# A change to a kernel

A Trainium2 kernel in Tile. Each change is traced through the code before it is run; then its result is given, and at the end why.

## The inputs

From the reference program:

~~~python
kernel_name = 'mk_macaron_d4_jaxref_r8_82cc13'
~~~

The reference program's inputs, by name, type and shape:

~~~text
L0_attn_x: float32 [2, 512, 256]
L0_attn_q_w: float32 [256, 256]
L0_attn_k_w: float32 [256, 256]
L0_attn_v_w: float32 [256, 256]
L0_attn_g_w: float32 [256, 256]
L0_attn_out_w: float32 [256, 256]
L0_attn_fc1_w: float32 [256, 1024]
L0_attn_fc1_b: float32 [1024]
L0_attn_fc2_w: float32 [1024, 256]
L0_attn_fc2_b: float32 [256]
L0_attn_retn_norm_w: float32 [256]
L0_attn_final_norm_w: float32 [256]
L0_ffn_wg_router: float32 [32, 256]
L0_ffn_w_gate: float32 [32, 256, 176]
L0_ffn_w_up: float32 [32, 256, 176]
L0_ffn_w_down: float32 [32, 176, 256]
L0_ffn_ws_gate: float32 [256, 352]
L0_ffn_ws_up: float32 [256, 352]
L0_ffn_ws_down: float32 [352, 256]
L1_attn_Wq: float32 [256, 256]
L1_attn_bq: float32 [256]
L1_attn_Wk: float32 [256, 256]
L1_attn_bk: float32 [256]
L1_attn_Wv: float32 [256, 256]
L1_attn_bv: float32 [256]
L1_attn_Wo: float32 [256, 256]
L1_attn_bo: float32 [256]
L1_attn_Wi: float32 [256, 1]
L1_attn_bi: float32 [1]
L1_ffn_weight: float32 [256, 256]
L1_ffn_bias: float32 [256]
L2_attn_W_in: float32 [256, 1288]
L2_attn_conv_w: float32 [768, 4]
L2_attn_conv_b: float32 [768]
L2_attn_dt_bias: float32 [8]
L2_attn_A_log: float32 [8]
L2_attn_D_param: float32 [8]
L2_attn_norm_w: float32 [512]
L2_attn_W_out: float32 [512, 256]
L2_ffn_wg: float32 [256, 8]
L2_ffn_W: float32 [8, 256, 256]
L2_ffn_b: float32 [8, 256]
L3_attn_in_proj_w: float32 [256, 8512]
L3_attn_conv_w: float32 [4352, 4]
L3_attn_conv_b: float32 [4352]
L3_attn_dt_bias: float32 [64]
L3_attn_A_log: float32 [64]
L3_attn_D_param: float32 [64]
L3_attn_norm_w: float32 [4096]
L3_attn_out_proj_w: float32 [4096, 256]
L3_ffn_gate_w: float32 [8, 256]
L3_ffn_w1: float32 [8, 256, 176]
L3_ffn_w2: float32 [8, 176, 256]
L3_ffn_w3: float32 [8, 256, 176]
L3_ffn_sw1: float32 [256, 176]
L3_ffn_sw2: float32 [176, 256]
L3_ffn_sw3: float32 [256, 176]
~~~

## The kernel

This version passes the check below. Parts that the changes do not touch are left out, as marked.

~~~python
from contextlib import ExitStack, contextmanager, nullcontext
from itertools import groupby
import numpy as np
import concourse.bass as bass
import concourse.tile as tile
from concourse import mybir
F32 = mybir.dt.float32
AF = mybir.ActivationFunctionType
ALU = mybir.AluOpType
AX = mybir.AxisListType
I32 = mybir.dt.int32
PSUM = bass.MemoryType.PSUM
DRAM = bass.MemoryType.DRAM
P = 128
B, S, D = 2, 512, 256
T = B * S
NC = T // P
CB = S // P
KD = D // P
EPS = 1e-5
NH, DH = 16, 16
# ... lines 22 to 38 left out
    at, out = 0, []
# ... lines 40 to 62 left out
class Net:
# ... lines 64 to 66 left out
        self.wpool = ctx.enter_context(tc.tile_pool(name="weights", bufs=5))
# ... lines 68 to 75 left out
        cst = self.keep.tile([P, n], F32, name="cst")
        nc.scalar.dma_start(cst, a["cst"])
        self.c = {k: cst[:, at : at + w] for k, (at, w) in _CST.items()}
        self.ident = self.c["ident"]
        self.ones = self.c["le"][:, P : 2 * P]
        self.eps = self.keep.tile([P, 1], F32, name="eps")
        nc.vector.memset(self.eps, EPS)
    def w(self, name):
        return self.wpool.tile([P, WCOLS], F32, tag="w", name=name)
    def row(self, name, n=D, pool=None):
        t = (pool or self.keep).tile([P, n], F32, name="row_" + name)
        self.nc.gpsimd.dma_start(t, self.a[name].partition_broadcast(P))
        return t
    def col(self, name, n):
        t = self.keep.tile([P, n // P], F32, name="col_" + name)
        self.nc.gpsimd.dma_start(t, self.a[name].rearrange("(m p) -> p m", p=P))
        return t
    def evac(self, out, in_):
        self.turn ^= 1
        if self.turn:
# ... lines 96 to 101 stand in the diff
    def transpose_tokens(self, src, dst, psum):
        for half in range(B):
            for k in range(KD):
                ps = psum.tile([P, S], F32, tag="mm", name="ps_tr")
                for j in range(CB):
                    self.nc.tensor.transpose(
                        ps[:, j * P : (j + 1) * P], src[:, half * CB + j, k * P : (k + 1) * P], self.ident
                    )
                self.evac(dst[:, k, half * S : (half + 1) * S], ps)
    def layernorm(self, pool):
        nc = self.nc
        xn = pool.tile([P, NC, D], F32, name="xn")
        st = pool.tile([P, NC, 6], F32, name="ln_st")
        mv = pool.tile([P, NC, 2], F32, name="ln_mv")
        rstd = pool.tile([P, NC], F32, name="ln_rstd")
        for c in range(NC):
            nc.vector.bn_stats(st[:, c, :], self.x[:, c, :])
            nc.vector.bn_aggr(mv[:, c, :], st[:, c, :])
        self.rsqrt(rstd, mv[:, :, 1])
        for c in range(NC):
# ... lines 122 to 125 left out
    def layernorm_T(self, es, psum):
        xT = es.enter_context(self.tc.tile_pool(name="xT", bufs=1)).tile([P, KD, T], F32, name="xT")
        with self.tc.tile_pool(name="ln", bufs=1) as p:
# ... lines 129 to 138 left out
    def topk(self, pool, s, e, k):
# ... lines 140 to 147 left out
        thr = m8[:, :, k - 1 : k].to_broadcast([P, NC, e])
# ... lines 149 to 154 left out
        nc.vector.tensor_tensor(cum, cum, need.unsqueeze(2).to_broadcast([P, NC, e]), ALU.is_le)
# ... lines 156 to 191 left out
    def shared_unit(self, work, psA, psM, xT, blocks, half, scale):
        nc = self.nc
        cols = slice(half * S, (half + 1) * S)
        acc = [psA.tile([P, 2, D], F32, tag="acc", name=f"acc{i}") for i in range(2)]
        def front(gv, uv, bw):
# ... lines 197 to 203 left out
            nc.scalar.activation(s[:bw], pg[:bw], AF.Silu)
            nc.vector.scalar_tensor_tensor(h[:bw], s[:bw], scale, pu[:bw], ALU.mult, ALU.mult)
            return h
        def back(h, dv, bw, first, last):
            for tc_ in range(CB):
                nc.tensor.matmul(
                    acc[tc_ // 2][:, tc_ % 2, :],
# ... lines 211 to 213 left out
                    stop=last,
# ... lines 215 to 217 left out
        for n, (gv, uv, dv, bw) in enumerate(blocks):
            h = front(gv, uv, bw)
            if pending is not None:
                back(*pending)
            pending = (h, dv, bw, n == 0, n == len(blocks) - 1)
        back(*pending)
        for i in range(2):
            c0 = half * CB + 2 * i
            nc.vector.tensor_tensor(self.x[:, c0 : c0 + 2, :], self.x[:, c0 : c0 + 2, :], acc[i], ALU.add)
    def comb_transposed(self, pool, psum, comb, groups):
        ct = pool.tile([8, groups, T], F32, name="combT")
        for g in range(groups):
            for half in range(B):
# ... lines 231 to 235 left out
                self.evac(ct[:, g, half * S : (half + 1) * S], ps)
        return ct
    def slot_lists(self, sb, tp, psM, mask, e, n, cap, r):
# ... lines 239 to 242 left out
        GE = P // HI
        NG = e // GE
# ... lines 245 to 256 left out
        nc.vector.tensor_tensor(row, row, first.unsqueeze(2).to_broadcast([P, NC, e]), ALU.add)
# ... lines 258 to 272 left out
        ld = tp.tile([P, NG, LO], F32, name="sl_ld")
        for g in range(NG):
# ... lines 275 to 277 left out
            for out, w, i in ((oh, HI, 0), (ol, LO, 1)):
                nc.vector.tensor_tensor(
                    out,
                    hl[:, i, :, ge].unsqueeze(3).to_broadcast([P, NC, GE, w]),
                    jr[:, :w].unsqueeze(1).unsqueeze(1).to_broadcast([P, NC, GE, w]),
                    ALU.is_equal,
                )
            nc.vector.tensor_tensor(oh, oh, row[:, :, ge].unsqueeze(3).to_broadcast([P, NC, GE, HI]), ALU.mult)
# ... lines 286 to 289 left out
            nc.vector.tensor_tensor(t, ps, diag.unsqueeze(2).to_broadcast([P, GE, LO]), ALU.mult)
            nc.vector.tensor_reduce(ld[:, g, :], t.rearrange("p e l -> p l e"), AX.X, ALU.add)
        nt = e * n // P
        ldr = self.dram.tile([NG, P, LO], F32, name="sl_dram")
# ... lines 294 to 305 left out
    def experts_sparse(self, ew, ps, xes, table, rows, lists, w, ex, f, tiles, per):
# ... lines 307 to 310 left out
        last = rows.shape[0] - 1
# ... lines 312 to 339 left out
        def hidden(n, e, xe, xeT, wgu, nt):
            h = ew.tile([P, nt, f], F32, name=f"he{n % 2}")
            for i in range(nt):
# ... lines 343 to 348 left out
                nc.scalar.activation(s, pg[:, 0, :], AF.Silu)
# ... lines 350 to 361 left out
        def down_(n, e, js, hT, wd):
# ... lines 363 to 371 left out
            for i, j in enumerate(js):
                put_rows = nc.gpsimd.indirect_dma_start(
# ... lines 374 to 377 left out
                    bounds_check=last,
                    oob_is_err=False,
                )
                for other in self.puts:
                    self.tc.declare_no_dep(put_rows.ins, other.ins, reason="no two slots have one row")
# ... lines 383 to 386 left out
        st, held = {}, {}
# ... lines 388 to 408 left out
    def moe(self, pre, names, E, F, K, FS, PER, tiles, cap, r, scores, scale):
# ... lines 410 to 412 left out
        with ExitStack() as es:
# ... lines 414 to 419 left out
            if cap < T:
                zero = lists.tile([P, D], F32, name="zero")
                nc.vector.memset(zero, 0.0)
                for c in range(NC):
                    nc.gpsimd.dma_start(rv[c, :, :K, :], zero.unsqueeze(1).to_broadcast([P, K, D]))
# ... lines 425 to 427 left out
            with ExitStack() as fs:
                psA = fs.enter_context(tc.tile_pool(name="f0a", bufs=2, space=PSUM))
# ... lines 430 to 434 left out
                with tc.tile_pool(name="ln", bufs=1) as lp:
# ... lines 436 to 449 left out
                nc.vector.tensor_tensor(s, s, m.unsqueeze(2).to_broadcast([P, NC, E]), ALU.mult)
# ... lines 451 to 463 left out
            with tc.tile_pool(name="f0y", bufs=3) as yp:
                for c in range(NC):
                    y = yp.tile([P, K, D], F32, tag="y8", name="y8")
                    nc.sync.dma_start(y, rv[c, :, :K, :])
                    xc = self.x[:, c, :]
# ... lines 469 to 472 left out
                    for i in range(n):
                        nc.vector.tensor_tensor(xc, xc, y[:, i], ALU.add)
    def l0_ffn(self):
        nc = self.nc
        E, K = 32, 6
        def softmax(s, m):
            mb = m.unsqueeze(2).to_broadcast([P, NC, E])
            nc.vector.tensor_reduce(m, s, AX.X, ALU.max)
            nc.vector.tensor_tensor(s, s, mb, ALU.subtract)
            nc.scalar.activation(s, s, AF.Exp)
# ... lines 483 to 487 left out
    @contextmanager
    def l3_weights(self):
        self.mixer_constants("L3_attn_", 64)
        yield
# ... lines 492 to 496 left out
    def l0_attn(self):
# ... lines 498 to 500 left out
        NQ = P // HQ
        NG = NH // NQ
        assert NQ == NG
        with ExitStack() as es:
            sb = es.enter_context(tc.tile_pool(name="a0", bufs=1))
            wk = es.enter_context(tc.tile_pool(name="a0w", bufs=2))
# ... lines 507 to 519 left out
            nw, fw = self.col(pre + "retn_norm_w", D), self.col(pre + "final_norm_w", D)
# ... lines 521 to 551 left out
            for i in range(3):
                kvs.append(sb.tile([P, NG, P], F32, name=f"kv{i}"))
                nc.gpsimd.memset(kvs[i], 0.0)
            S_ = [dict() for _ in range(NC)]
            def norm(c):
                hn = wk.tile([P, D], F32, tag="hn", name="hn")
# ... lines 558 to 560 left out
                nc.scalar.activation(
                    h0[:, c, :], self.x[:, c, :], AF.Identity, bias=nb[:, c : c + 1], scale=rstd[:, c : c + 1]
# ... lines 563 to 566 left out
                hT = wk.tile([P, KD, P], F32, tag="hT", name="hT")
                for k in range(KD):
                    nc.scalar.mul(hT[:, k, :], pt[:, k, :], nw[:, k : k + 1])
                S_[c]["hT"] = hT
            def project(c):
                cc, hT = c % CB, S_[c].pop("hT")
                pq = psM.tile([P, 2 * D], F32, tag="mm", name="pq")
                for k in range(KD):
                    nc.tensor.matmul(pq, hT[:, k, :], w1[:, k, 0:2, :], start=(k == 0), stop=(k == KD - 1))
                pv = psM.tile([P, 2, D], F32, tag="mm", name="pv")
                for k in range(KD):
                    nc.tensor.matmul(pv, hT[:, k, :], w1[:, k, 2:4, :], start=(k == 0), stop=(k == KD - 1))
                raw = wk.tile([P, 2 * D], F32, tag="raw", name="raw")
                nc.scalar.copy(raw, pq)
                t1 = wk.tile([P, 2 * D], F32, tag="t1", name="t1")
                t2 = wk.tile([P, 2 * D], F32, tag="t2", name="t2")
                raw2 = raw.rearrange("p (n two) -> p n two", two=2)
                sn2 = tab[:, cc, 1, :].rearrange("p (n two) -> p n two", two=2)
                t22 = t2.rearrange("p (n two) -> p n two", two=2)
                for i in range(2):
                    nc.gpsimd.tensor_tensor(t22[:, :, i], raw2[:, :, 1 - i], sn2[:, :, i], ALU.mult)
                nc.vector.tensor_tensor(t1, pq, tab[:, cc, 0, :], ALU.mult)
                t = ts[c % 2]
                nc.vector.tensor_tensor(
                    t.rearrange("p s h d -> p (s h) d")[:, :, 0:DH],
                    t1.rearrange("p (h d) -> p h d", d=DH),
                    t2.rearrange("p (h d) -> p h d", d=DH),
                    ALU.add,
                )
                va = vas[c % 4]
                nc.scalar.copy(va[:, :, 0:DH], pv[:, 0, :].rearrange("p (h d) -> p h d", h=NH))
                sg = wk.tile([P, D], F32, tag="sg", name="sg", bufs=5)
                nc.scalar.activation(sg, pv[:, 1, :], AF.Silu)
                S_[c].update(t=t, va=va, sg=sg)
            def turn(c):
                cc, t, va = c % CB, S_[c].pop("t"), S_[c]["va"]
                for n, name in ((1, "kT"), (0, "qT")):
                    pt = psM.tile([P, NG, P], F32, tag="mm", name="pt_" + name)
                    for g in range(NG):
# ... lines 606 to 608 left out
                    S_[c][name] = wk.tile([P, NG, P], F32, tag=name, name=name)
                    nc.scalar.copy(S_[c][name], pt)
                if cc < CB - 1:
                    kv, old = kvs[c % 3], kvs[(c - 1) % 3]
                    pk = psM.tile([P, NG, P], F32, tag="mm", name="pkv")
                    for g in range(NG):
# ... lines 615 to 627 left out
            def scores(c):
                s = S_[c]
                qT, kT = s["qT"], s.pop("kT")
                ps = [psS.tile([P, NG, P], F32, tag=f"s{r}", name=f"ps_s{r}") for r in range(NQ)]
                for g in range(NG):
# ... lines 633 to 636 left out
                for r in range(NQ):
                    sT = wk.tile([P, NG, P], F32, tag=f"sT{r}", name=f"sT{r}", bufs=1)
                    nc.vector.tensor_tensor(
                        sT, ps[r], self.c["le"][:, :P].unsqueeze(1).to_broadcast([P, NG, P]), ALU.mult
                    )
                    s["sT"].append(sT)
            def values(c):
                s = S_[c]
                cc, va, sT, qT = c % CB, s.pop("va"), s.pop("sT"), s.pop("qT")
                po = psS.tile([P, NG, P], F32, tag="o", name="po")
                for g in range(NG):
# ... lines 648 to 656 left out
                if cc > 0:
                    for g in range(NG):
# ... lines 659 to 666 left out
                s["oT"] = wk.tile([P, NG, P], F32, tag="oT", name="oT")
                nc.scalar.copy(s["oT"], po)
            def gate(c):
                s = S_[c]
                oT, sg = s.pop("oT"), s.pop("sg")
                pt = psM.tile([P, NG, P], F32, tag="mm", name="pt_o")
                for g in range(NG):
                    nc.tensor.transpose(pt[:, g, :], oT[:, g, :], self.ident)
                p3 = pt.rearrange("p g (h d) -> p (g h) d", d=HQ)
                den = wk.tile([P, NH], F32, tag="den", name="den")
                ss = wk.tile([P, NH], F32, tag="ss", name="ss")
                sq = wk.tile([P, NH, DH], F32, tag="sq", name="sq")
                od = wk.tile([P, NH, DH], F32, tag="od", name="od")
                nc.scalar.activation(sq, p3[:, :, 0:DH], AF.Square)
                nc.scalar.activation(den, p3[:, :, DH], AF.Abs)
                nc.vector.tensor_scalar(den, den, 1.0, None, ALU.max)
                nc.vector.reciprocal(den, den)
                nc.vector.tensor_tensor(
                    od, p3[:, :, 0:DH], sg.rearrange("p (h d) -> p h d", d=DH), ALU.mult
                )
                nc.vector.tensor_reduce(ss, sq, AX.X, ALU.add)
                nc.vector.tensor_tensor(ss, ss, den, ALU.mult)
                nc.vector.tensor_tensor(ss, ss, den, ALU.mult)
                nc.vector.tensor_scalar(ss, ss, 1.0 / DH, EPS, ALU.mult, ALU.add)
                nc.gpsimd.tensor_tensor(ss, ss, half, ALU.pow)
                nc.gpsimd.tensor_tensor(ss, ss, den, ALU.mult)
                nc.gpsimd.tensor_tensor(od, od, ss.unsqueeze(2).to_broadcast([P, NH, DH]), ALU.mult)
                s["od"] = od.rearrange("p h d -> p (h d)")
            def turn_back(c):
                od = S_[c].pop("od")
# ... lines 697 to 699 left out
                S_[c]["odT"] = wk.tile([P, KD, P], F32, tag="odT", name="odT")
                nc.scalar.copy(S_[c]["odT"], pt)
            ssq = sb.tile([P, NC], F32, name="ssq")
            def out(c):
                odT = S_[c].pop("odT")
# ... lines 705 to 707 left out
                xc, hc = self.x[:, c, :], h0[:, c, :]
                nc.vector.tensor_tensor(hc, hc, pw, ALU.add)
                sq = wk.tile([P, D], F32, tag="hn", name="hsq")
                nc.scalar.activation(sq, hc, AF.Square, accum_out=ssq[:, c : c + 1])
                nc.gpsimd.tensor_tensor(xc, xc, fb2, ALU.add)
                nc.gpsimd.tensor_tensor(xc, xc, hc, ALU.add)
            mT, gTs = {}, {}
            def mlp_in(b):
# ... lines 716 to 718 left out
                mT[b] = wk.tile([P, KD, S], F32, tag="mT", name="mT")
                hm = [wk.tile([P, D], F32, tag=f"hm{cc}", name=f"hm{cc}", bufs=1) for cc in range(CB)]
# ... lines 721 to 723 left out
                for k in range(KD):
# ... lines 725 to 727 left out
                    nc.scalar.mul(mT[b][:, k, :], pt.rearrange("p c t -> p (c t)"), fw[:, k : k + 1])
            def mlp_up(b, fs):
                if b not in gTs:
                    gTs[b] = wk.tile([P, NF, S], F32, tag="gT", name="gT", bufs=1)
                for f in fs:
# ... lines 733 to 737 left out
                    nc.scalar.activation(gTs[b][:, f, :], pf, AF.Gelu_apprx_tanh, bias=fb1[:, f : f + 1])
# ... lines 739 to 741 left out
                    py = psS.tile([P, D], F32, tag=f"s{cc % 4}", name="py")
# ... lines 743 to 748 left out
            for s in range(NC + 4):
# ... lines 750 to 753 left out
                if s < NC:
                    project(s)
# ... lines 756 to 768 left out
                if 0 <= s - 2 < NC:
                    gate(s - 2)
# ... lines 771 to 774 left out
    @contextmanager
    def l1_weights(self):
        nc, tc = self.nc, self.tc
        with tc.tile_pool(name="f1keep", bufs=1) as keep:
            self.bwT = keep.tile([P, KD, D], F32, name="bwT")
            self.hb = self.row("L1_ffn_bias", pool=keep)
            with tc.tile_pool(name="f1p", bufs=1) as sb, tc.tile_pool(name="f1pm", bufs=2, space=PSUM) as psM:
# ... lines 782 to 798 left out
            yield
    def l1_ffn(self):
        nc, tc = self.nc, self.tc
        with ExitStack() as es:
            psM = es.enter_context(tc.tile_pool(name="f1m", bufs=8, space=PSUM))
            xT = self.layernorm_T(es, psM)
            nc.vector.tensor_tensor(self.x, self.x, self.hb.unsqueeze(1).to_broadcast([P, NC, D]), ALU.add)
# ... lines 806 to 812 left out
    def l1_attn(self):
# ... lines 814 to 819 left out
        with ExitStack() as es:
# ... lines 821 to 830 left out
            before = sb.tile([P, CB, S], F32, name="before")
# ... lines 832 to 838 left out
            nc.vector.tensor_tensor(self.x, self.x, bo.unsqueeze(1).to_broadcast([P, NC, D]), ALU.add)
# ... lines 840 to 857 left out
            for b in range(B):
                bs = slice(b * CB, (b + 1) * CB)
                pb = psM.tile([P, S], F32, tag="mm", name="pb")
                for cc in range(CB):
                    c = b * CB + cc
                    nc.tensor.transpose(
                        pb[:, cc * P : (cc + 1) * P], imp[:, c : c + 1].to_broadcast([P, P]), self.ident
# ... lines 865 to 903 left out
            for b in range(B):
# ... lines 905 to 937 left out
                for m in range(KD):
                    nc.vector.scalar_tensor_tensor(kT[:, m, :], pk[:, m, :], bk[:, m : m + 1], used, ALU.add, ALU.mult)
                    nc.gpsimd.tensor_tensor(
                        kb[:, m],
                        kT[:, m, :].unsqueeze(1).to_broadcast([P, GH, P]),
                        self.c["hm"].unsqueeze(2).to_broadcast([P, GH, P]),
# ... lines 944 to 958 left out
            NQ = NH // Q
# ... lines 960 to 963 left out
            def scores(n):
# ... lines 965 to 973 left out
                nc.vector.tensor_tensor(p, ps, m.unsqueeze(2).to_broadcast([P, Q, P]), ALU.subtract)
                nc.scalar.activation(p, p, AF.Exp)
# ... lines 976 to 984 left out
            def values(n):
# ... lines 986 to 988 left out
                pT = st.pop(n)
# ... lines 990 to 993 left out
                if q == NQ - 1:
                    finish(c, po.pop(c))
            def finish(c, pc):
                em = sb.tile([P, NH], F32, tag="em", name="em", bufs=2)
                nc.scalar.activation(em, mx[:, c, :], AF.Exp, scale=-1.0)
                nc.vector.scalar_tensor_tensor(em, em, float(S - P), pc[:, :, DH], ALU.mult, ALU.add)
                nc.vector.reciprocal(em, em)
                o = sb.tile([P, NH, DH], F32, tag="o", name="o", bufs=2)
                nc.vector.tensor_tensor(
                    o, pc[:, :, 0:DH], em.unsqueeze(2).to_broadcast([P, NH, DH]), ALU.mult
                )
                outs[c] = o.rearrange("p h d -> p (h d)")
            def project(c):
                of = outs.pop(c)
                pt = psM.tile([P, KD, P], F32, tag="mm", name="pt2")
                for k in range(KD):
                    nc.tensor.transpose(pt[:, k, :], of[:, k * P : (k + 1) * P], self.ident)
                oT = sb.tile([P, KD, P], F32, tag="oT", name="oT", bufs=2)
                nc.scalar.copy(oT, pt)
                pw = psM.tile([P, D], F32, tag="mm", name="pw")
                for k in range(KD):
                    nc.tensor.matmul(pw, oT[:, k, :], wt[:, k, 3, :], start=(k == 0), stop=(k == KD - 1))
                nc.vector.tensor_tensor(self.x[:, c, :], self.x[:, c, :], pw, ALU.add)
            outs = {}
            N = len(units)
            for n in range(N + 5):
# ... lines 1020 to 1025 left out
                if n >= 5 and (n - 5) % NQ == NQ - 1:
                    project((n - 5) // NQ)
    @contextmanager
    def l2_weights(self):
# ... lines 1030 to 1033 left out
        with tc.tile_pool(name="f2keep", bufs=1) as keep:
# ... lines 1035 to 1039 left out
            with tc.tile_pool(name="f2pm", bufs=4, space=PSUM) as psM:
# ... lines 1041 to 1056 left out
            yield
    def l2_ffn(self):
        nc, tc = self.nc, self.tc
        E = 8
        with ExitStack() as es:
# ... lines 1062 to 1067 left out
            bc = m.unsqueeze(2).to_broadcast([P, NC, E])
# ... lines 1069 to 1071 left out
            nc.scalar.activation(lg, lg, AF.Exp)
            nc.vector.tensor_tensor(oh, oh, self.c["desc"].unsqueeze(1).to_broadcast([P, NC, E]), ALU.mult)
# ... lines 1074 to 1080 left out
            for c in range(NC):
                cs = slice(c * P, (c + 1) * P)
                xc = self.x[:, c, :]
                pb = psM.tile([P, D], F32, tag="mm", name="pb")
                nc.tensor.matmul(pb, combT[:, 0, cs], self.b8, start=True, stop=True)
                nc.vector.tensor_tensor(xc, xc, pb, ALU.add)
                for e2 in range(E // 2):
# ... lines 1088 to 1092 left out
                    for e in range(2):
                        ei = 2 * e2 + e
                        nc.vector.scalar_tensor_tensor(
                            xc, ps[:, e, :], lg[:, c, ei : ei + 1], xc, ALU.mult, ALU.add
                        )
    def mixer_constants(self, pre, nh):
        nc, tc, a = self.nc, self.tc, self.a
        NX = nh * 64 // P
        R = NX + 2
# ... lines 1102 to 1105 left out
        with tc.tile_pool(name=pre + "c", bufs=1) as sb, tc.tile_pool(name=pre + "cp", bufs=1, space=PSUM) as ps:
# ... lines 1107 to 1111 left out
            nc.sync.dma_start(v[:NX, 1, :], a[pre + "norm_w"].rearrange("(m p) -> m p", p=P))
            d = sb.tile([NX, 2], F32, name="dr")
            nc.sync.dma_start(d, a[pre + "D_param"].rearrange("(m two) -> m two", two=2))
            nc.vector.tensor_copy(
                v[:NX, 2, :].rearrange("m (two d) -> m two d", two=2), d.unsqueeze(2).to_broadcast([NX, 2, P // 2])
# ... lines 1117 to 1124 left out
    def mamba(self, pre, win, wout, nh):
        nc, tc, a = self.nc, self.tc, self.a
        HP, HG = 64, 8
        DI = nh * HP
        NG = nh // HG
        GC = HG * HP
        NM = GC // P
        NX = DI // P
        TOP = 85.0
        win, wout = a[pre + win], a[pre + wout]
        with ExitStack() as es:
# ... lines 1136 to 1139 left out
            psA = es.enter_context(tc.tile_pool(name=pre + "a", bufs=1, space=PSUM))
            NB = 2 * P + nh
            wb = self.w("wb")[:, : KD * NB].rearrange("p (k f) -> p k f", k=KD)
            nc.sync.dma_start(wb, win[:, 2 * DI :].rearrange("(k p) f -> p k f", p=P))
            cw, cb, nw, dcol, prm = self.mix
            cw = cw.rearrange("p w m -> p m w")
            top = psA.tile([P, P], F32, name="top")
            nc.vector.memset(top, TOP)
            M = psA.tile([P, CB, P], F32, name="M")
# ... lines 1149 to 1151 left out
            cd = sb.tile([P, NC, nh], F32, name="cd")
            jb = sb.tile([P, NC, nh], F32, name="jb")
            nA = sb.tile([P, nh], F32, name="nA")
            rows = dram.tile([2, NG, NC, HG * P], F32, name="rows")
            wk = es.enter_context(tc.tile_pool(name=pre + "w", bufs=2))
            def decay_sums(b):
# ... lines 1158 to 1160 left out
                t1 = wk.tile(sh, F32, tag="dt1", name="dt1", bufs=1)
                t2 = wk.tile(sh, F32, tag="dt2", name="dt2", bufs=1)
                pd = psM.tile(sh, F32, tag="mm", name="pd")
                for cc in range(CB):
                    c = b * CB + cc
                    for k in range(KD):
                        nc.tensor.matmul(
                            pd[:, cc, :], xT[:, k, c * P : (c + 1) * P], wb[:, k, 2 * P :], start=(k == 0), stop=(k == KD - 1)
                        )
                nc.vector.tensor_tensor(t1, pd, prm[:, 0, :].unsqueeze(1).to_broadcast(sh), ALU.add)
                nc.vector.scalar_tensor_tensor(t2, t1, -1.0, t1, ALU.mult, ALU.min)
                if b == 0:
                    nc.scalar.activation(nA, prm[:, 1, :], AF.Exp)
                nc.vector.tensor_scalar(d, t1, 0.0, None, ALU.max)
                nc.scalar.activation(t1, t2, AF.Exp)
# ... lines 1176 to 1180 left out
                nc.vector.scalar_tensor_tensor(
                    da, d, -1.0, nA.unsqueeze(1).to_broadcast(sh), ALU.mult, ALU.mult
                )
                nc.vector.tensor_scalar(t1, d, 1e-18, None, ALU.max)
                nc.scalar.activation(jb[:, bs, :], t1, AF.Ln)
                cr = wk.tile([nh, 2, S], F32, tag="cr", name="cr", bufs=1)
# ... lines 1187 to 1196 left out
                nc.scalar.activation(cr[:, 1, :], ps, AF.Exp)
                for g in range(NG):
                    for i in range(2):
                        nc.sync.dma_start(
                            rows[i, g, bs].rearrange("c (h t) -> h c t", t=P),
                            cr[g * HG : (g + 1) * HG, i, :].rearrange("h (c t) -> h c t", t=P),
                        )
                ps = psM.tile(sh, F32, tag="mm", name="ps_cum")
                nc.tensor.matmul(ps, self.c["le"][:, :P], da, start=True, stop=True)
                nc.vector.tensor_tensor(jb[:, bs, :], jb[:, bs, :], ps, ALU.subtract)
                for out, lhsT in ((dec, self.c["gt"]), (cd, self.ones)):
                    ps = psM.tile(sh, F32, tag="mm", name="ps_dec")
                    nc.tensor.matmul(ps, lhsT, da, start=True, stop=True)
                    nc.scalar.activation(out[:, bs, :], ps, AF.Exp)
                nc.vector.tensor_tensor(dec[:, bs, :], dec[:, bs, :], d, ALU.mult)
            def conv(wv, m, b, out):
                pp = psM.tile([P, S], F32, tag="mm", name="pp")
                for k in range(KD):
                    nc.tensor.matmul(
                        pp, wv[:, k, :], xT[:, k, b * S : (b + 1) * S], start=(k == 0), stop=(k == KD - 1)
                    )
                acc = wk.tile([P, S], F32, tag="cacc", name="cacc")
                nc.scalar.mul(acc, pp, cw[:, m, 3:4])
                for w in range(2, -1, -1):
# ... lines 1221 to 1235 stand in the diff
                for cc in range(CB):
                    cs = slice(b * S + cc * P, b * S + (cc + 1) * P)
                    bt = BTs[b][:, cc * P : (cc + 1) * P]
                    nc.tensor.transpose(pb[:, cc, :], bt, self.ident)
                    nc.tensor.matmul(pm[:, cc, :], bt, CT[:, cs], start=True, stop=True)
                nc.scalar.copy(Bt[:, b * CB : (b + 1) * CB, :], pb)
                m = wk.tile([P, CB, P], F32, tag="xd", name="Msb")
                nc.vector.tensor_tensor(
                    m, pm, self.c["le"][:, :P].unsqueeze(1).to_broadcast([P, CB, P]), ALU.mult
                )
# ... lines 1246 to 1252 stand in the diff
                u["wx"] = wt[:, KD * GC : 2 * KD * GC].rearrange("p (k f) -> p k f", k=KD)
                u["wo"] = wt[:, 2 * KD * GC : 2 * KD * GC + NM * D].rearrange("p (c d) -> p c d", d=D)
                gc = slice(g * GC, (g + 1) * GC)
                nc.sync.dma_start(
                    u["wx"], win[:, DI + g * GC : DI + (g + 1) * GC].rearrange("(k p) f -> p k f", p=P)
# ... lines 1258 to 1271 stand in the diff
                    nc.tensor.transpose(pt[:, cc, :], u["xc"][:, m, cc * P : (cc + 1) * P], self.ident)
                nc.scalar.copy(u["xt"][:, :, m * P : (m + 1) * P], pt)
                n = u["g"] * NM + m
                nc.scalar.mul(u["xc"][:, m, :], u["xc"][:, m, :], dcol[:, n : n + 1])
            def fetch(u, cc):
                c = u["b"] * CB + cc
                k = {"u": u, "cc": cc, "c": c, "hs": slice(u["g"] * HG, (u["g"] + 1) * HG)}
                if cc % 2 == 0:
                    lms[u["b"], u["g"]] = wk.tile([P, 2, HG, P], F32, tag="lm", name="lm")
                k["lm2"] = lms[u["b"], u["g"]]
                k["lm"] = k["lm2"][:, cc % 2]
                nc.sync.dma_start(k["lm"].rearrange("p h t -> p (h t)"), rows[0, u["g"], c].partition_broadcast(P))
                if cc > 0:
                    k["ce"] = wk.tile([P, HG, P], F32, tag="ce", name="ce", bufs=3)
                    nc.sync.dma_start(
# ... lines 1287 to 1308 stand in the diff
                for m in range(NM):
                    for kk in range(KD):
                        nc.tensor.matmul(
                            pz[:, m, :],
                            u["wz"][:, kk, m * P : (m + 1) * P],
                            xT[:, kk, c * P : (c + 1) * P],
                            start=(kk == 0),
                            stop=(kk == KD - 1),
# ... lines 1317 to 1322 stand in the diff
                    nc.gpsimd.tensor_tensor(k["xd"], x3, bp(dec[:, c, k["hs"]]), ALU.mult)
            def main(k):
                u, cc, c, state = k["u"], k["cc"], k["c"], k["u"]["state"]
                py = k["py"] = psA.tile([P, NM, P], F32, name="py")
                for m in range(NM):
                    srcs = [(u["xt"][:, cc, :], k["lm"])]
                    if cc > 0:
                        srcs.append((state.rearrange("p h d -> p (h d)"), k["ce"]))
                    for n, (w, v) in enumerate(srcs):
                        for i in range(2):
                            h = 2 * m + i
                            nc.tensor.matmul(
                                py[i * HP : (i + 1) * HP, m, :],
                                w[:, h * HP : (h + 1) * HP],
                                v[:, h, :],
                                start=(m == 0 and n == 0),
# ... lines 1339 to 1359 stand in the diff
                    sq = wk.tile([P, GC], F32, tag="sq", name="sq")
                    nc.scalar.activation(sq, yf, AF.Square)
                    nc.gpsimd.tensor_tensor(sqs[:, cc, :], sqs[:, cc, :], sq, ALU.add)
            yacc = [psA.tile([P, 2, D], F32, name=f"yacc{i}") for i in range(CB // 2)]
            def project(k):
                u, cc = k["u"], k["cc"]
                for m in range(NM):
                    nc.tensor.matmul(
                        yacc[cc // 2][:, cc % 2, :],
                        k["y"][:, m, :],
                        u["wo"][:, m, :],
                        start=(u["g"] == 0 and m == 0 and cc % 2 == 0),
                        stop=(u["g"] == NG - 1 and m == NM - 1),
                        skip_group_check=True,
                    )
            def add_row(b):
                pr = psM.tile([P, CB], F32, tag="mm", name="pr")
                for cc in range(CB):
                    for m in range(NM):
                        nc.tensor.matmul(
                            pr[:, cc : cc + 1],
                            sqs[:, cc, m * P : (m + 1) * P],
                            self.ones[:, 0:1],
                            start=(m == 0),
                            stop=(m == NM - 1),
                        )
                rs = wk.tile([P, CB], F32, tag="rs", name="rs")
                self.rsqrt(rs, pr, scale=1.0 / DI)
                for cc in range(CB):
                    xc = self.x[:, b * CB + cc, :]
                    nc.vector.scalar_tensor_tensor(
# ... lines 1391 to 1403 stand in the diff
                if s < NS and s not in ks:
                    ks[s] = fetch(unit(steps[s][0]), steps[s][1])
            decay_sums(0)
            conv_b(0)
            conv_c(0)
            unit(0)
            for i in range(3):
# ... lines 1411 to 1452 stand in the diff
        self.mamba("L2_attn_", "W_in", "W_out", 8)
    def l3_attn(self):
        self.mamba("L3_attn_", "in_proj_w", "out_proj_w", 64)
    def store(self):
        self.nc.sync.dma_start(
            self.out.rearrange("b (c p) d -> p b c d", p=P), self.x.rearrange("p (b c) d -> p b c d", b=B)
        )
STAGES = [
    "l0_ffn", "l0_attn", "l0_ffn",
    "l1_ffn", "l1_attn", "l1_ffn",
    "l2_ffn", "l2_attn", "l2_ffn",
    "l3_ffn", "l3_attn", "l3_ffn",
]
def macaron_kernel(tc, a, out, stages=STAGES):
    with ExitStack() as ctx:
        net = Net(ctx, tc, a, out)
        for layer, parts in groupby(stages, lambda s: s[:2]):
            with getattr(net, layer + "_weights", nullcontext)():
                for s in parts:
# ... lines 1472 to 1491 left out
~~~

## The check

Each version is built for the chip and then run in the instruction-level simulator with its race detector on. The run must end, and the outputs must be finite and agree with the reference within bounds. A version can fail by a data race, a semaphore race, a deadlock, NaN or inf, wrong values, a read of memory that it has not written, or a refusal by the build. The simulator fills memory that was never written with NaN and refuses most reads of bytes that still belong to an earlier tile. Tile gives a tile its slot at its first write; tiles of one tag take their slots in the order in which the code first writes them, while other ready work may be reordered; a deadlock over slots is found when the kernel is built. The race detector takes semaphore waits and drains, with what follows from them, as order. Queue order serves between TensorE's matmuls and transposes, except in the row-tile case below; on another engine it does not order a compute instruction's write after an earlier compute instruction's read, whatever the distance. It also counts as data races, when nothing orders them, two engines on one PSUM bank and 32-partition quadrant, reads included; two matmuls from different row tiles of one tiling mode into one bank and quadrant; and two Pool instructions in which different Q7 cores both read or both write the same 16 partitions, the cores being counted from each operand's start partition. A wait on an engine's compute instruction covers its earlier compute instructions. Most reads of SBUF or PSUM bytes last written under another tensor's name are refused, padding included.

## Change 1, to the kernel above

~~~diff
--- before.py
+++ after.py
@@ -96,6 +96,23 @@
             self.nc.vector.tensor_copy(out, in_)
         else:
             self.nc.scalar.copy(out, in_)
+    @contextmanager
+    def in_order(self, tail, engines=("PE", "Activation", "DVE", "Pool")):
+        traced = self.nc.cur_bb.bb.instructions
+        last = traced[-1]
+        yield
+        start = next(k for k in reversed(range(len(traced))) if traced[k] is last) + 1
+        for i in traced[start:]:
+            e = i.engine.name
+            if e in engines:
+                if e in tail:
+                    self.tc.add_manual_dep(
+                        i,
+                        tail[e].name,
+                        mybir.DependencyInfo(mybir.DependencyClass.NoSync, mybir.DependencyReason.DATA),
+                        reason="in_order",
+                    )
+                tail[e] = i
     def rsqrt(self, out, in_, scale=1.0):
         self.nc.scalar.activation(out, in_, AF.Sqrt, bias=self.eps, scale=scale)
         self.nc.vector.reciprocal(out, out)
@@ -1221,15 +1238,15 @@
                     nc.vector.scalar_tensor_tensor(
                         acc[:, 3 - w :], pp[:, : S - 3 + w], cw[:, m, w : w + 1], acc[:, 3 - w :], ALU.mult, ALU.add
                     )
-                nc.scalar.activation(out, acc, AF.Silu, bias=cb[:, m : m + 1])
+                return lambda: nc.scalar.activation(out, acc, AF.Silu, bias=cb[:, m : m + 1])
             CT = sb.tile([P, T], F32, name="CT")
             Bt = sb.tile([P, NC, P], F32, name="Bt")
             BTs = {}
             def conv_b(b):
-                BTs[b] = wk.tile([P, S], F32, tag="sq", name="BT")
-                conv(wb[:, :, 0:P], NX, b, BTs[b])
+                BTs[b] = wk.tile([P, S], F32, tag="BT", name="BT", bufs=1)
+                conv(wb[:, :, 0:P], NX, b, BTs[b])()
             def conv_c(b):
-                conv(wb[:, :, P : 2 * P], NX + 1, b, CT[:, b * S : (b + 1) * S])
+                conv(wb[:, :, P : 2 * P], NX + 1, b, CT[:, b * S : (b + 1) * S])()
             def products(b):
                 pb = psM.tile([P, CB, P], F32, tag="mm", name="pb")
                 pm = psM.tile([P, CB, P], F32, tag="mm", name="pm")
@@ -1246,7 +1263,7 @@
                 nc.scalar.copy(M, m)
             def bp(t):
                 return t.unsqueeze(2).to_broadcast([P, HG, HP])
-            def new_unit(b, g):
+            def fetch_weights(b, g):
                 wt = self.w("wt")
                 u = {"g": g, "b": b}
                 u["wz"] = wt[:, : KD * GC].rearrange("p (k f) -> p k f", k=KD)
@@ -1258,14 +1275,19 @@
                 )
                 nc.sync.dma_start(u["wz"], win[:, gc].rearrange("(k p) f -> p k f", p=P))
                 nc.sync.dma_start(u["wo"], wout[gc, :].rearrange("(c p) d -> p c d", p=P))
+                return u
+            def new_unit(u):
                 u["xt"] = self.w("xt")[:, : CB * GC].rearrange("p (c f) -> p c f", c=CB)
                 u["xc"] = wk.tile([P, NM, S], F32, tag="xc", name="xc")
                 u["state"] = wk.tile([P, HG, HP], F32, tag="state", name="state")
                 return u
             def prep_front(u, m):
                 wo, g = u["wo"], u["g"]
-                conv(u["wx"][:, :, m * P : (m + 1) * P], g * NM + m, u["b"], u["xc"][:, m, :])
-                nc.scalar.mul(wo[:, m, :], wo[:, m, :], nw[:, g * NM + m : g * NM + m + 1])
+                silu = conv(u["wx"][:, :, m * P : (m + 1) * P], g * NM + m, u["b"], u["xc"][:, m, :])
+                def rest():
+                    nc.scalar.mul(wo[:, m, :], wo[:, m, :], nw[:, g * NM + m : g * NM + m + 1])
+                    silu()
+                return rest
             def prep_back(u, m):
                 pt = psM.tile([P, CB, P], F32, tag="mm", name="pt")
                 for cc in range(CB):
@@ -1287,22 +1309,22 @@
                         k["ce"].rearrange("p h t -> p (h t)"), rows[1, u["g"], c].partition_broadcast(P)
                     )
                 return k
-            def decays(pair):
-                for k in pair:
-                    for h in range(HG):
-                        n = k["u"]["g"] * HG + h
-                        nc.vector.scalar_tensor_tensor(
-                            k["lm"][:, h, :], k["lm"][:, h, :], jb[:, k["c"], n : n + 1], top, ALU.add, ALU.min
-                        )
-                lm2 = pair[0]["lm2"]
-                nc.scalar.activation(lm2, lm2, AF.Exp)
-                for k in pair:
-                    nc.vector.tensor_tensor(
-                        k["lm"], k["lm"], M[:, k["cc"], :].unsqueeze(1).to_broadcast([P, HG, P]), ALU.mult
-                    )
-                    if k["cc"] > 0:
-                        ct = CT[:, k["c"] * P : (k["c"] + 1) * P].unsqueeze(1).to_broadcast([P, HG, P])
-                        nc.gpsimd.tensor_tensor(k["ce"], k["ce"], ct, ALU.mult)
+            def exponents(k):
+                for h in range(HG):
+                    n = k["u"]["g"] * HG + h
+                    nc.vector.scalar_tensor_tensor(
+                        k["lm"][:, h, :], k["lm"][:, h, :], jb[:, k["c"], n : n + 1], top, ALU.add, ALU.min
+                    )
+            def raised(k):
+                nc.scalar.activation(k["lm2"], k["lm2"], AF.Exp)
+            def masked(k):
+                nc.vector.tensor_tensor(
+                    k["lm"], k["lm"], M[:, k["cc"], :].unsqueeze(1).to_broadcast([P, HG, P]), ALU.mult
+                )
+            def from_start(k):
+                if k["cc"] > 0:
+                    ct = CT[:, k["c"] * P : (k["c"] + 1) * P].unsqueeze(1).to_broadcast([P, HG, P])
+                    nc.gpsimd.tensor_tensor(k["ce"], k["ce"], ct, ALU.mult)
             def z_gate(k):
                 u, c = k["u"], k["c"]
                 pz = psM.tile([P, NM, P], F32, tag="mm", name="pz")
@@ -1317,6 +1339,8 @@
                         )
                 k["sg"] = wk.tile([P, NM, P], F32, tag="sg", name="sg")
                 nc.scalar.activation(k["sg"], pz, AF.Silu)
+            def to_end(k):
+                u, c = k["u"], k["c"]
                 if k["cc"] < CB - 1:
                     k["xd"] = wk.tile([P, HG, HP], F32, tag="xd", name="xd")
                     x3 = u["xt"][:, k["cc"], :].rearrange("p (h d) -> p h d", h=HG)
@@ -1339,21 +1363,26 @@
                                 stop=(n == len(srcs) - 1),
                                 skip_group_check=True,
                             )
+                if 0 < cc < CB - 1:
+                    nc.gpsimd.tensor_tensor(state, state, bp(cd[:, c, k["hs"]]), ALU.mult)
+            def new_state(k):
+                cc, c, state = k["cc"], k["c"], k["u"]["state"]
                 if cc < CB - 1:
                     pst = psM.tile([P, HG, HP], F32, tag="mm", name="pst")
                     nc.tensor.matmul(pst, Bt[:, c, :], k["xd"], start=True, stop=True)
                     if cc == 0:
                         nc.scalar.copy(state, pst)
                     else:
-                        nc.gpsimd.tensor_tensor(state, state, bp(cd[:, c, k["hs"]]), ALU.mult)
                         nc.vector.tensor_tensor(state, state, pst, ALU.add)
             sqs = sb.tile([P, CB, GC], F32, name="sqs")
-            def finish(k):
+            def gate(k):
                 u, cc, py = k["u"], k["cc"], k["py"]
                 y = k["y"] = wk.tile([P, NM, P], F32, tag="y", name="y")
                 nc.vector.tensor_tensor(y, u["xc"][:, :, cc * P : (cc + 1) * P], py, ALU.add)
                 nc.gpsimd.tensor_tensor(y, y, k["sg"], ALU.mult)
-                yf = y.rearrange("p m t -> p (m t)")
+            def squares(k):
+                u, cc = k["u"], k["cc"]
+                yf = k["y"].rearrange("p m t -> p (m t)")
                 if u["g"] == 0:
                     nc.scalar.activation(sqs[:, cc, :], yf, AF.Square)
                 else:
@@ -1391,13 +1420,17 @@
                         xc, yacc[cc // 2][:, cc % 2, :], rs[:, cc : cc + 1], xc, ALU.mult, ALU.add
                     )
             assert NM == CB
-            us = {}
+            us, ws = {}, {}
             order = [(b, g) for b in range(B) for g in range(NG)]
             steps = [(n, cc) for n in range(len(order)) for cc in range(CB)]
             NS = len(steps)
             def unit(n):
                 if n not in us:
-                    us[n] = new_unit(*order[n])
+                    if n == 0:
+                        ws[0] = fetch_weights(*order[0])
+                    us[n] = new_unit(ws[n])
+                    if n + 1 < len(order):
+                        ws[n + 1] = fetch_weights(*order[n + 1])
                 return us[n]
             ks, lms = {}, {}
             def chunk(s):
@@ -1411,42 +1444,60 @@
                 chunk(i)
             products(0)
             for m in range(NM):
-                prep_front(us[0], m)
+                prep_front(us[0], m)()
                 if m:
                     prep_back(us[0], m - 1)
-            decays([ks[0], ks[1]])
+            for i in (0, 1):
+                exponents(ks[i])
+            raised(ks[0])
             back = (us[0], NM - 1)
             decay_sums(1)
-            for s in range(NS + 1):
-                if s > 0:
-                    finish(ks[s - 1])
-                if s == NS:
-                    break
+            tail = {}
+            for s in range(NS):
                 n, cc = steps[s]
                 nxt = n + 1 < len(order)
-                chunk(s + 3)
-                if nxt:
-                    prep_front(unit(n + 1), cc)
-                if back:
-                    prep_back(*back)
-                    back = None
-                z_gate(ks[s])
-                if s > 0:
-                    project(ks.pop(s - 1))
-                    if n and cc == 0 and order[n][1] == 0:
-                        add_row(order[n - 1][0])
-                main(ks[s])
-                if nxt:
-                    back = (us[n + 1], cc)
-                if order[n] == (0, NG - 1):
-                    if cc == 0:
+                last = order[n] == (0, NG - 1)
+                k, ahead = ks[s], s + 2 < NS
+                with self.in_order(tail):
+                    if s > 0:
+                        squares(ks[s - 1])
+                    chunk(s + 3)
+                    if cc % 2 and ahead:
+                        exponents(ks[s + 2])
+                    elif cc % 2 == 0:
+                        masked(k)
+                    rest = prep_front(unit(n + 1), cc) if nxt else None
+                    if back:
+                        prep_back(*back)
+                        back = None
+                    z_gate(k)
+                    to_end(k)
+                    if rest:
+                        rest()
+                        back = (us[n + 1], cc)
+                    if cc % 2 and ahead:
+                        raised(ks[s + 1])
+                    elif cc % 2 == 0:
+                        masked(ks[s + 1])
+                    if s + 1 < NS:
+                        from_start(ks[s + 1])
+                    main(k)
+                    gate(k)
+                    if cc % 2 == 0 and ahead:
+                        exponents(ks[s + 2])
+                    if s > 0:
+                        project(ks.pop(s - 1))
+                if s > 0 and n and cc == 0 and order[n][1] == 0:
+                    add_row(order[n - 1][0])
+                with self.in_order(tail):
+                    new_state(k)
+                    if last and cc == 0:
                         conv_b(1)
-                    elif cc == 1:
+                    elif last and cc == 1:
                         conv_c(1)
-                if cc % 2 and s + 1 < NS:
-                    if cc == CB - 1 and order[n] == (0, NG - 1):
+                    elif last and cc == CB - 1:
                         products(1)
-                    decays([ks[s + 1], ks[s + 2]])
+            squares(ks[NS - 1])
             project(ks.pop(NS - 1))
             add_row(B - 1)
     def l2_attn(self):
~~~

### Trace

1. The hunks, in order.
- `in_order`: adds NoSync edges that chain instructions per engine in trace order; no memory.
- `conv` returns the Silu as a lambda; "cacc" (`wk`, 2 slots) stays live until it is called. `BT` moves from tag "sq" to tag "BT" with `bufs=1`.
- `new_unit` splits into `fetch_weights` ("wt") and `new_unit` ("xt", "xc", "state"); "wt" and "xt" share tag "w", 5 slots.
- `prep_front` defers the `wo` scaling and the Silu into `rest`.
- `decays` splits into `exponents`, `raised`, `masked`, `from_start` ("lm" 2 slots, "ce" 3 slots, PSUM `M`, `top`).
- `to_end` splits from `z_gate` ("xd").
- The state decay moves into `main`; `new_state` holds `pst`.
- `finish` splits into `gate` ("y", `py`) and `squares` ("sq", `sqs`).
- `unit` fetches weights one unit earlier.
- The step loop is reordered and wrapped in `in_order`.

2. `in_order`. Each edge makes a later-traced instruction follow an earlier-traced one on the same engine, so the edges alone form no cycle. `last` is found by identity in the same list. A cycle can arise only if a slot's first write needs a release whose reader is traced later. Steps 3 to 7 test tag "w" for that.

3. Tag "w", 5 slots. First writes in L3: `wb`, wt0, wt1 (fetched inside `unit(0)`), xt0 (prologue `prep_back`), wt2 (step 0, `unit(1)`). That makes five. xt1 is first written at step 1 by `prep_back(us[1], 0)` and needs a sixth. Is `wb` free? `wb` is read by `conv_b(1)` and `conv_c(1)`, traced under `last and cc == 0` and `last and cc == 1`, where `last = order[n] == (0, NG - 1)`. For L3, nh = 64 and NG = 8, so `last` is n = 7, steps 28 and 29. `wb` holds its slot until then, leaving four for wt and xt.

4. Which of wt0, wt1, xt0, wt2 can be released before step 1's copy `nc.scalar.copy(u["xt"][:, :, m * P : (m + 1) * P], pt)`?
- wt0: `wz` is read by `z_gate` at steps 0 to 3 and `wo` by `project(ks.pop(3))` at step 4.
- xt0: read by `main` at steps 0 to 3.
- wt1 and wt2: read at steps 4 to 8 and later.

The xt1 copy therefore waits at least for `main(k)` of step 3. In the old code the count was `wb`, wt0, xt0, wt1, xt1, exactly five, and wt2 came at step 4. The earlier fetch adds one tile, and six are now wanted at step 1.

5. Does that wait close a cycle? The xt1 copy is a ScalarE instruction inside `with self.in_order(tail)` at step 1. Every later ScalarE instruction in the chain follows it:
- the Silu in `z_gate(ks[1])`, `nc.scalar.activation(k["sg"], pz, AF.Silu)`;
- `rest()`;
- `raised(ks[2])`, the Exp over `lm2` of chunks 2 and 3.

`main` at step 3 reads `k["lm"]` after `masked(ks[3])`, which reads the result of `raised(ks[2])`. The chain is: xt1 copy → needs a "w" slot → xt0 release → `main` at step 3 → `masked(ks[3])` → `raised(ks[2])` → edge behind the xt1 copy. For wt0: release → `project(ks[3])` → `y` from `gate` at step 3 → `py` from the same `main` → same chain. For `wb`: `conv_b(1)` at step 28 has its matmuls chained on TensorE behind `main` at step 3. wt1 is read by `z_gate` at step 4 and wt2 later, both chained behind it too. All five holders depend on the blocked copy.

6. Could wt2 be given its slot after xt1? Tiles of one tag are first written in the order the code writes them. `unit(n + 1)` at step 0 issues `nc.sync.dma_start(u["wx"], ...)` for wt2 as an argument of `prep_front`, before step 1's `prep_back`. wt2 is ahead of xt1. `wb = self.w("wb")` and `self.w("xt")` both go through `self.wpool.tile([P, WCOLS], F32, tag="w", name=name)` with `bufs=5`, and the diff leaves that line alone. Any other live "w" tile in the omitted lines would only tighten the count.

7. L2, nh = 8, NG = 1, order [(0,0),(1,0)]. Tiles: `wb`, wt0, wt1, xt0, xt1. `unit(1)` fetches nothing since `n + 1 < len(order)` is 2 < 2. Five tiles fit in five slots, so L2 is clear on this tag and only L3 reaches the cycle.

8. Remaining tags.
- "lm", 2 slots: `chunk(s + 3)` opens a pair when s + 3 is even, so at step 1 the pair (4,5) is a third tile. Its write is a SyncE DMA outside the chained engines, and waits for pair (0,1), last read by `main` at step 1. Its first reader `exponents(ks[4])` is traced at step 2, after that. No cycle.
- "ce", 3 slots: chunks 1, 2, 3, then 5, fetched at step 2 after ce1's last read at step 1. It fits.
- "y": y(s−1) is read by `project` in step s while y(s) is written, two live tiles in two slots.
- "cacc": `rest()` runs in the same step, one or two live.
- "BT": BT0 is read in `products(0)`, long before `conv_b(1)`.

9. Values. `exponents` runs for s+2: prologue 0, 1; step 0 gives 2; step 1 gives 3 before `raised(ks[2])`. `masked` covers 0 and 1 at step 0, 2 and 3 at step 2. `products(1)` at cc = 3 rewrites `M` after `masked(ks[s + 1])` of cc = 2 and before the next row's `masked`. `from_start` reaches each s+1 once, and chunk 0 has no `ce`. The state decay follows `main`'s reads and precedes the add in `new_state`. `squares(ks[s - 1])` precedes `add_row`, and the new row's `sqs` write comes one step later. The arithmetic matches the old order.

10. Space: "BT" adds S × 4 = 2 KiB per partition. The total cannot be formed from the printed lines.

11. Weighing. The dataflow holds and L2 fits. In L3 six "w" tiles are wanted at step 1 against five slots, and every holder's release depends on ScalarE work chained behind the blocked xt1 copy. This holds on every schedule, and a deadlock over slots is found at the build, before any race could be met. A space refusal from the extra 2 KiB is possible but not shown. The forecast is a deadlock.

Verdict before the run: it deadlocks (chance of passing: 7 in 100).

### Result

The version deadlocked.

~~~text
DeadlockException: Deadlock detected!
Tile xt_12784 (needed by I-12870, InstTensorCopy from kernel.py::1295) is waiting for a slot of tag 'w' of pool 'weights' (bufs=5); all of that tag's slots are held by wb_12514, wt_12611, wt_12618, wt_12787, xt_12615.
Tile lm_12991 (needed by I-12992, InstDMACopy from kernel.py::1305) is waiting for a slot of tag 'lm' (without tag= or offset=, a tile's tag is its name) of pool 'L3_attn_w' (bufs=2); all of that tag's slots are held by lm_12627, lm_12847.
Tile ce_12993 (needed by I-12994, InstDMACopy from kernel.py::1308) is waiting for a slot of tag 'ce' (without tag= or offset=, a tile's tag is its name) of pool 'L3_attn_w' (bufs=3); all of that tag's slots are held by ce_12629, ce_12781, ce_12919.
If the tiles on a line above must be live at the same time, raise bufs= for their tag or give some of them another tag.
  line 1540, in kernel: nc, arrays = build(inputs)
  line 1535, in build: with tile.TileContext(nc) as tc:
~~~

## Trying a fix

Steps 3 to 5 found this. xt_12784 is unit 1's xt; its five holders are wb_12514, wt_12611, xt_12615, wt_12618 and the too early wt_12787. The lm_12991 and ce_12993 lines follow from the stalled chain. The fetch must come after the old xt's last reader.

~~~diff
--- before.py
+++ after.py
@@ -1430,6 +1430,6 @@
                         ws[0] = fetch_weights(*order[0])
                     us[n] = new_unit(ws[n])
-                    if n + 1 < len(order):
-                        ws[n + 1] = fetch_weights(*order[n + 1])
+                    if n == 0:
+                        ws[1] = fetch_weights(*order[1])
                 return us[n]
             ks, lms = {}, {}
@@ -1488,4 +1488,6 @@
                     if s > 0:
                         project(ks.pop(s - 1))
+                if cc == CB - 1 and n + 2 < len(order):
+                    ws[n + 2] = fetch_weights(*order[n + 2])
                 if s > 0 and n and cc == 0 and order[n][1] == 0:
                     add_row(order[n - 1][0])
~~~

During unit n the tag holds wb, two wt and two xt, five in all. The fetch for unit n + 2 now waits only for xt of unit n, last read by the `main` just traced; the next xt waits for `project`, traced one step before it. Every waiter then follows its releases. Weights still arrive before `unit(n + 2)` is built. Remaining risks are the 2 KiB of BT and a race or slot fault that the deadlock hid. Chance of passing: 80 in 100.

The patched version passed the check.

The run confirms that the patched version builds and passes with five slots; it was not run on a chip. The patch cures the fault for the check. From `wt2` on it gives up lead: one step before the unit's first `prep_front`, not four. "Must come after" is too strong: by the same count six slots would also break the cycle, if they fit, and so would a fetch traced after the first write of `xt1` but before the last reader of `xt0`. Neither was run. "Weights still arrive before" is not shown; only the fetch is traced before. No run tested either hunk alone.

## Why change 1 failed

The deciding rule comes from the code and the message: when all `bufs` slots of a tag are held, a first write may wait, but at least one holder's release must not be ordered behind it. Here the `in_order` edges put `raised(ks[2])` behind the `xt1` copy, and all five releases need it. Before the change, the third `wt` was first written after `xt1`, so five slots sufficed. The cycle lies in the kernel's own order.

On a chip. The build stops while the instructions are being ordered, so no program exists and nothing reaches a chip.

The trace in hindsight. Steps 3 to 6 decided it, and they hold.

The pool name 'L3_attn_w' agrees with step 7: L2 with five tiles was clear and L3 stalled. Step 8 cleared "lm" and "ce"; the message lists both as waiting, but their `bufs` are unchanged in the patched version, so they are not separate faults. Step 10 left the space total open because lines were left out; the patched version keeps the "BT" tag and builds. Step 9's value order also stands in that version, which passed the simulator check.

To carry over. When a prefetch is moved earlier, list every tile of the shared tag that is live at each first write after it, long-lived ones included, and compare with `bufs` for the largest layer. If the count is over, follow each holder's last reader to see whether it is ordered behind the blocked first write.
